# A change to a kernel

A Trainium2 kernel in raw Bass. Each change is traced through the code before it is run; then its result is given, and at the end why.

## The inputs

From the reference program:

~~~python
kernel_name = 'mk_xattn_ffn_d1_seqx_r8_2c93f0'
~~~

The reference program's inputs, by name, type and shape:

~~~text
x: float32 [16, 128, 256]
ctx_512: float32 [16, 128, 64]
L0_xattn_Wc: float32 [256, 256]
L0_xattn_bc: float32 [256]
L0_ffn_W1: float32 [1024, 256]
L0_ffn_b1: float32 [1024]
L0_ffn_W2: float32 [256, 1024]
L0_ffn_b2: float32 [256]
L0_ffn_s_act1: float32 [1]
L0_ffn_s_act2: float32 [1]
~~~

## The kernel

This version passes the check below. Parts that the changes do not touch are left out, as marked.

~~~python
import concourse.bass as bass
from concourse import mybir
from contextlib import ExitStack
def xattn_ffn(nc, x, ctx_512, Wc, bc, W1, b1, W2, b2, s_act1, s_act2, out):
    f32, bf16 = mybir.dt.float32, mybir.dt.bfloat16
    RMAX = bass.bass_isa.ReduceOp.max
    ALU, ACT, AX = mybir.AluOpType, mybir.ActivationFunctionType, mybir.AxisListType
    NB, S, D = x.shape
    DK = ctx_512.shape[2]
    F = W1.shape[0]
    H, G = 16, 4
    HD = D // H
    HG = H // G
    NH = H + G
    W = D + DK
    COMBO = 6
    KR = COMBO * HD
    KM = KR + 2
    DH = D // 128
    NF = F // 128
    RING = 4
    LAST = 4
    NG = 4
    BG = NB // NG
    TG = BG * S
    EPS = 1e-5
    MAGIC = 1.5 * 2.0 ** 23
    QMAX, QMIN, UMAX = 7.0, -8.0, 15.0
    IMAX = 2.0 ** 22
    es = ExitStack()
    with es:
        def sb(name, shape, dt):
            return es.enter_context(nc.sbuf_tensor(name, shape, dt))
        def sem(name):
            return es.enter_context(nc.semaphore(name))
        X = sb("X", [S, NB, D], f32)
        QK = sb("QK", [S, NB + 1, W], f32)
        X1 = sb("X1", [S, NB, D], f32)
        Y = sb("Y", [S, NB, D], bf16)
        PARTS = sb("PARTS", [S, 2, NH, COMBO, HD], bf16)
        REST = sb("REST", [S, 2, W], f32)
        QS = sb("QS", [KM, RING, H, S], bf16)
        KS = sb("KS", [KM, RING, G, S], bf16)
        NMAX = sb("NMAX", [S, 2, H], f32)
        NMP = sb("NMP", [S, 2, 2 * H], bf16)
        NMT = sb("NMT", [2 * H, 2, S], bf16)
        V1 = sb("V1", [S, 2, G, 32], f32)
        PR = sb("PR", [S, 2, G, HG * S], f32)
        OT = sb("OT", [128, HG * S], f32)
        RSUM = sb("RSUM", [S, H], f32)
        ON = sb("ON", [S, G, HG, HD], f32)
        ONT = sb("ONT", [128, DH, S], f32)
# ... lines 53 to 61 left out
        YA = sb("YA", [S, 2, D], f32)
        YB = sb("YB", [S, 2, D], f32)
        HALF = sb("HALF", [S, NB], f32)
        IDF = sb("IDF", [128, 128], f32)
        IDB = sb("IDB", [128, 128], bf16)
        MAG = sb("MAG", [128, 1], f32)
        BC = sb("BC", [S, D], f32)
        B2 = sb("B2", [S, D], f32)
        B2Q = sb("B2Q", [S, D], f32)
        B1 = sb("B1", [128, NF], f32)
        B1Q = sb("B1Q", [128, NF], f32)
        SA = sb("SA", [128, 2], f32)
        SC = sb("SC", [128, 16], f32)
        WCR = sb("WCR", [128, DH, D], f32)
        WCT = sb("WCT", [128, DH, D], f32)
        W1R = sb("W1R", [128, NF, D], f32)
        W2R = sb("W2R", [128, DH, F], f32)
        W1Q = sb("W1Q", [128, NF, D], bf16)
        W2Q = sb("W2Q", [128, DH, F], bf16)
        W1T = sb("W1T", [128, DH, F], bf16)
        W2T = sb("W2T", [128, NF, D], bf16)
        YT = sb("YT", [128, 2, DH, TG], bf16)
        HF = sb("HF", [128, 2, TG], f32)
        HM = sb("HM", [128, 2, TG], f32)
        HQ = sb("HQ", [128, 2, NF, TG], bf16)
        OUT = sb("OUT", [S, 2, BG, D], f32)
        TB1 = sb("TB1", [128, NF], f32)
        TB2 = sb("TB2", [S, D], f32)
        AMAX = sb("AMAX", [128, 2], f32)
        EPST = sb("EPST", [128, 1], f32)
        WARM = sb("WARM", [128, 1], f32)
        def bank(name):
            return es.enter_context(nc.psum_tensor(name, [128, 512], f32))
        P_MAX = [bank("P_MAX0"), bank("P_MAX1")]
        P_EXP = [bank("P_EXP0"), bank("P_EXP1")]
        P_QT = bank("P_QT")
        P_KT = bank("P_KT")
        P_AT = bank("P_AT")
        P_PJ = bank("P_PJ")
        P_H = [P_MAX[0], P_MAX[1], P_EXP[0]]
        P_O = [P_AT, P_PJ]
        P_YT = P_QT
        def as_bf16(t):
            return t[:, :].bitcast(bf16)
        x_in = [sem(f"x_in{c}") for c in range(5)]
        ctx_in = [sem(f"ctx_in{c}") for c in range(2)]
        bc_in, wc_in, w1_in, w2_in, small_in = sem("bc_in"), sem("wc_in"), sem("w1_in"), sem("w2_in"), sem("small_in")
        zeroed, consts_ready = sem("zeroed"), sem("consts_ready")
        ones_done = sem("ones_done")
        st1_done, mv1_done, ve1_done, rs1_done, q_done = (sem(n) for n in ("st1_done", "mv1_done", "ve1_done", "rs1_done", "q_done"))
        part1_done, rest_done, part2_done, part3_done = (sem(n) for n in ("part1_done", "rest_done", "part2_done", "part3_done"))
        xb_done, v1_done = sem("xb_done"), sem("v1_done")
        qt_done, qs0_done, qs1_done = sem("qt_done"), sem("qs0_done"), sem("qs1_done")
        kt_done, ks_done = sem("kt_done"), sem("ks_done")
        smax_done, max_done, nmp1_done, nmp2_done = sem("smax_done"), sem("max_done"), sem("nmp1_done"), sem("nmp2_done")
        nmt_done, nmts_done = sem("nmt_done"), sem("nmts_done")
        nm_row = [sem("nm_row0"), sem("nm_row1")]
        sexp_done, exp_done, at_done, ats_done = sem("sexp_done"), sem("exp_done"), sem("at_done"), sem("ats_done")
# ... lines 120 to 122 left out
        ya_done, yb_done, y_done = sem("ya_done"), sem("yb_done"), sem("y_done")
        wct_done, wcts_done = sem("wct_done"), sem("wcts_done")
        amax_done, amaxall_done, scales = sem("amax_done"), sem("amaxall_done"), sem("scales")
        wm_done, wq_done, wt_done, wts_done = sem("wm_done"), sem("wq_done"), sem("wt_done"), sem("wts_done")
        x1b_done, warm_done = sem("x1b_done"), sem("warm_done")
        yt_done, yts_done, h_done, relu_done, hm_done, hq_done = (sem(n) for n in ("yt_done", "yts_done", "h_done", "relu_done", "hm_done", "hq_done"))
        o_done, res_done = sem("o_done"), sem("res_done")
        out_sent = [sem("out_sent0"), sem("out_sent1")]
        CH = [(0, 1), (1, 4), (4, 8), (8, 12), (12, 16)]
        CC = [(0, 4), (4, 16)]
        AMX, AMA, RMX, SW, S1SW, RS1SW, CH_, S2SW, RS2SW, RSA1, RSA2 = 0, 1, 2, 4, 6, 7, 8, 9, 10, 11, 12
        QH, KH = slice(0, H), slice(H, NH)
        QSLOTS = {1: (QH, slice(0, 3)), 2: (QH, slice(3, 5)), 3: (QH, slice(5, 6))}
        KSLOTS = {1: (KH, slice(1, 6, 2)), 2: (KH, slice(0, 5, 4)), 3: (KH, slice(2, 3))}
        def static(b):
            return isinstance(b, int)
        def there(b, first=0, last=NB - 1):
            return not static(b) or first <= b <= last
        def wait(eng, s, value):
            if not static(value) or value > 0:
                eng.wait_ge(s, value)
        def pipeline(eng, step, head=None):
            head = head or (lambda it, u: None)
            for it in range(LAST):
                head(it, it)
                step(it, it)
            head(LAST, 0)
            with eng.Fori(LAST // RING, NB // RING) as k:
                for u in range(RING):
                    step(k * RING + u, u)
                    head(k * RING + u + 1, (u + 1) % RING)
            for it in range(NB, NB + LAST):
                step(it, it % RING)
                head(it + 1, (it + 1) % RING)
        def nm_rows(it, u, lag):
            return (it - u) * 16 + 32 * ((u - lag) // 2 + 1)
        block = es.enter_context(nc.Block())
        @block.sync
        def _(sp):
            def load_x(c):
                a, b = CH[c]
                sp.dma_start(X[:, a:b, :], x[a:b].rearrange("b s d -> s b d")).then_inc(x_in[c], 16)
            def load_ctx(c):
                a, b = CC[c]
                sp.dma_start(QK[:, a:b, D:W], ctx_512[a:b].rearrange("b s d -> s b d")).then_inc(ctx_in[c], 16)
            load_x(0)
            load_ctx(0)
            load_x(1)
            sp.dma_start(BC[:, :], bc.rearrange("(a n) -> a n", a=1).to_broadcast([S, D])).then_inc(bc_in, 16)
            load_x(2)
            sp.dma_start(WCR[:, :, :], Wc.rearrange("(j p) k -> p j k", p=128)).then_inc(wc_in, 16)
            load_ctx(1)
            load_x(3)
            sp.dma_start(W1R[:, :, :], W1.rearrange("(j p) k -> p j k", p=128)).then_inc(w1_in, 16)
            load_x(4)
            sp.dma_start(W2R[:, :, :], W2.rearrange("(j p) k -> p j k", p=128)).then_inc(w2_in, 16)
            with nc.allow_non_contiguous_dma(reason="1024 biases, one to a partition and tile"):
                sp.dma_start(B1[:, :], b1.rearrange("(j p) -> p j", p=128)).then_inc(small_in, 16)
            sp.dma_start(B2[:, :], b2.rearrange("(a n) -> a n", a=1).to_broadcast([S, D])).then_inc(small_in, 16)
            sp.dma_start(SA[:, 0:1], s_act1.rearrange("(a n) -> a n", a=1).to_broadcast([128, 1])).then_inc(small_in, 16)
            sp.dma_start(SA[:, 1:2], s_act2.rearrange("(a n) -> a n", a=1).to_broadcast([128, 1])).then_inc(small_in, 16)
            def step(it, u):
                b, r = it - 2, (u - 2) % RING
                if there(b):
                    sp.wait_ge(nmts_done, b + 1)
                    for part in range(2):
                        sp.dma_start(QS[KR + part:KR + part + 1, r, :, :],
                                     NMT[part * H:part * H + H, r % 2, :]).then_inc(nm_row[r % 2], 16)
            pipeline(sp, step)
            for n in range(NG):
                sp.wait_ge(res_done, BG * (n + 1))
                sp.dma_start(out[n * BG:(n + 1) * BG].rearrange("b s d -> s b d"),
                             OUT[:, n % 2, :, :]).then_inc(out_sent[n % 2], 16)
            sp.wait_ge(out_sent[0], 16 * (NG // 2))
            sp.wait_ge(out_sent[1], 16 * (NG // 2))
        @block.gpsimd
        def _(pool):
# ... lines 200 to 205 left out
            for t in (IDF, IDB):
                pool.affine_select(out=t[:, :], in_=t[:, :], compare_op=ALU.not_equal, fill=1.0, base=0,
                                   pattern=[[-1, 128]], channel_multiplier=1).then_inc(consts_ready, 1)
            def rstd1(c):
                a, b = CH[c]
                pool.wait_ge(mv1_done, b)
                pool.tensor_scalar(VE1[:, a:b], MV1[:, a:b, 1], EPS, float(HD), ALU.add, ALU.mult).then_inc(ve1_done, 1)
                pool.wait_ge(ve1_done, c + 1)
                pool.tensor_tensor(RS1[:, a:b], VE1[:, a:b], HALF[:, a:b], ALU.pow).then_inc(rs1_done, 1)
            rstd1(0)
            pool.memset(V1[:, :, :, HD:32], 0.0).then_inc(zeroed, 1)
            pool.wait_ge(zeroed, 5)
            pool.memset(V1[:, :, :, HD:HD + 1], 1.0).then_inc(v1_done, 1)
            rstd1(1)
            def rest(b, r):
                pool.wait_ge(part1_done, 2 * (b + 1))
                wait(pool, part3_done, 2 * (b - 1))
                pool.tensor_tensor(REST[:, r % 2, :].rearrange("p (h d) -> p h d", d=HD),
                                   QK[:, b, :].rearrange("p (h d) -> p h d", d=HD),
                                   PARTS[:, r % 2, :, 1, :], ALU.subtract).then_inc(rest_done, 1)
            def part3(b, r):
                pool.wait_ge(part2_done, 2 * (b + 1))
                rest_ = REST[:, r % 2, :].rearrange("p (h d) -> p h d", d=HD)
                for hs, slot in QSLOTS[3], KSLOTS[3]:
                    pool.tensor_tensor(PARTS[:, r % 2, hs, slot, :], rest_[:, hs, :].unsqueeze(2), PARTS[:, r % 2, hs, 4:5, :],
                                       ALU.subtract).then_inc(part3_done, 1)
            rest(0, 0)
            part3(0, 0)
            pool.wait_ge(bc_in, 16)
            def step(it, u):
                if static(it) and it + 2 < len(CH):
                    rstd1(it + 2)
                if static(it) and it == NB:
                    pool.wait_ge(amax_done, 2)
                    pool.partition_all_reduce(AMAX[:, :], SC[:, AMX:AMX + 2], 128, RMAX).then_inc(amaxall_done, 2)
                if there(it + 1, 0, NB):
                    rest(it + 1, (u + 1) % RING)
                if there(it):
                    pool.wait_ge(q_done, it + 1)
                    pool.tensor_tensor(X[:, it, :], X[:, it, :], BC[:, :], ALU.add).then_inc(xb_done, 1)
                if there(it - 2):
                    b, r = it - 2, (u - 2) % RING
                    wait(pool, at_done, b - 1)
                    pool.wait_ge(ctx_in[0 if static(b) and b < CC[0][1] else 1], 16)
                    pool.tensor_copy(V1[:, r % 2, :, 0:HD],
                                     QK[:, b, D:W].rearrange("p (g d) -> p g d", g=G)).then_inc(v1_done, 1)
                if there(it + 1, 0, NB):
                    part3(it + 1, (u + 1) % RING)
                if there(it - 4):
                    b, r = it - 4, (u - 4) % RING
                    pool.wait_ge(mv2_done, b + 1)
                    pool.tensor_tensor(VE2[:, r:r + 1], MV2[:, r, 1:2], EPST[:, :], ALU.add).then_inc(ve2_done, 1)
                    pool.wait_ge(ve2_done, b + 1)
                    pool.tensor_tensor(RS2[:, r:r + 1], VE2[:, r:r + 1], HALF[:, 0:1], ALU.pow).then_inc(rs2_done, 1)
                    if static(b) and b == 0:
                        pool.wait_ge(scales, 1)
                    pool.wait_ge(rs2_done, b + 1)
                    pool.tensor_tensor(RQ2[:, r:r + 1], RS2[:, r:r + 1], SC[:, RSA1:RSA1 + 1], ALU.mult).then_inc(rq2_done, 1)
# ... lines 264 to 269 left out
        def _(dve):
            vec = nc.vector
            vec.memset(KS[KR:KM, :, :, :], 1.0).then_inc(ones_done, 1)
            def stats1(c):
                a, b = CH[c]
                dve.wait_ge(x_in[c], 16)
                for i in range(a, b):
                    vec.bn_stats(ST1[:, i, :], X[:, i, :]).then_inc(st1_done, 1)
                for i in range(a, b):
                    dve.wait_ge(st1_done, i + 1)
                    vec.bn_aggr(MV1[:, i, :], ST1[:, i, :]).then_inc(mv1_done, 1)
            def norm1(c):
                a, b = CH[c]
                dve.wait_ge(rs1_done, c + 1)
                for i in range(a, b):
                    vec.tensor_scalar(QK[:, i, 0:D], X[:, i, :], MV1[:, i, 0:1], RS1[:, i:i + 1],
                                      ALU.subtract, ALU.mult).then_inc(q_done, 1)
            def small(ins, n):
                ins.then_inc(scales, 1)
                dve.wait_ge(scales, n)
            stats1(0)
            stats1(1)
            norm1(0)
            norm1(1)
            dve.wait_ge(small_in, 64)
            small(vec.reciprocal(SC[:, RSA1:RSA1 + 2], SA[:, 0:2]), 1)
            dve.wait_ge(wct_done, 1)
            vec.tensor_copy(WCT[:, :, :], P_PJ[:, :].rearrange("p (j n) -> p j n", j=DH)).then_inc(wcts_done, 1)
            def row_max(b, r, g):
                i = b * HG + g
                dve.wait_ge(smax_done, i + 1)
                if g == 0:
                    wait(dve, nmp2_done, b - 1)
                vec.tensor_reduce(NMAX[:, r % 2, g * HG:(g + 1) * HG],
                                  P_MAX[g % 2][:, :].rearrange("p (h t) -> p h t", t=S),
                                  AX.X, ALU.max, negate=True).then_inc(max_done, 1)
            def round_any(dst, src, n):
                small(vec.tensor_scalar(dst[0], src, IMAX, -IMAX, ALU.min, ALU.max), n)
                small(vec.tensor_tensor(dst[1], src, dst[0], ALU.subtract), n + 1)
                small(vec.tensor_scalar(dst[0], dst[0], MAGIC, MAGIC, ALU.add, ALU.subtract), n + 2)
                small(vec.tensor_tensor(dst[1], dst[1], dst[0], ALU.add), n + 3)
            def head(it, u):
                if there(it - 4):
                    b = it - 4
# ... lines 314 to 332 left out
            def step(it, u):
# ... lines 334 to 342 left out
                if there(it):
                    dve.wait_ge(kt_done, it + 1)
                    wait(dve, sexp_done, G * (it - RING + 1))
                    vec.tensor_copy(KS[0:KR, r, :, :], as_bf16(P_KT)[0:KR, 0:G * S].rearrange("p (g t) -> p g t", t=S)).then_inc(ks_done, 1)
                if there(it - 4):
                    b, r = it - 4, (u - 4) % RING
                    dve.wait_ge(proj_done, b + 1)
                    dve.wait_ge(xb_done, b + 1)
                    vec.tensor_tensor(X1[:, b, :], P_PJ[:, D:2 * D], X[:, b, :], ALU.add).then_inc(x1_done, 1)
                    dve.wait_ge(x1_done, b + 1)
                if there(it - 1):
                    row_max(it - 1, (u - 1) % RING, 2)
                if there(it - 4):
                    b, r = it - 4, (u - 4) % RING
                    vec.bn_stats(ST2[:, r, :], X1[:, b, :]).then_inc(st2_done, 1)
                    if not (static(it) and it == LAST):
                        wait(dve, y_done, b - RING + 1) if static(b) else None
                    dve.wait_ge(st2_done, b + 1)
                if there(it - 1):
                    row_max(it - 1, (u - 1) % RING, 3)
# ... lines 363 to 370 left out
                    vec.tensor_tensor(NMP[:, r % 2, H:2 * H], NMAX[:, r % 2, :], NMP[:, r % 2, 0:H],
                                      ALU.subtract).then_inc(nmp2_done, 1)
                if static(it):
                    if it + 2 < len(CH):
                        stats1(it + 2)
                        norm1(it + 2)
                    if it == 3:
                        vec.memset(QK[:, NB, :], 0.0).then_inc(q_done, 1)
                    if it == 1:
                        dve.wait_ge(w1_in, 16)
                        vec.tensor_reduce(SC[:, AMX:AMX + 1], W1R[:, :, :], AX.XY, ALU.max,
                                          apply_absolute_value=True).then_inc(amax_done, 1)
                    if it == 3:
                        dve.wait_ge(w2_in, 16)
                        vec.tensor_reduce(SC[:, AMX + 1:AMX + 2], W2R[:, :, :], AX.XY, ALU.max,
                                          apply_absolute_value=True).then_inc(amax_done, 1)
                    if it == NB:
                        weight_scales()
                    if it == NB + 1:
                        biases()
                    if it in (NB + 1, NB + 2):
                        w = it - NB - 1
                        dve.wait_ge(wm_done, w + 1)
                        src, dst = ((W1R, W1Q), (W2R, W2Q))[w]
                        vec.tensor_scalar(dst[:, :, :], src[:, :, :], MAGIC, 1.0, ALU.subtract, ALU.mult).then_inc(wq_done, 1)
            def weight_scales():
                dve.wait_ge(amaxall_done, 2)
                small(vec.reciprocal(SC[:, RMX:RMX + 2], AMAX[:, :]), 2)
                small(vec.tensor_scalar(SC[:, RMX:RMX + 2], SC[:, RMX:RMX + 2], QMAX, 1.0, ALU.mult, ALU.mult), 3)
                small(vec.tensor_scalar(SC[:, SW:SW + 2], AMAX[:, :], 1.0 / QMAX, 1.0, ALU.mult, ALU.mult), 4)
                small(vec.tensor_tensor(SC[:, S1SW:S1SW + 1], SA[:, 0:1], SC[:, SW:SW + 1], ALU.mult), 5)
                small(vec.tensor_tensor(SC[:, S2SW:S2SW + 1], SA[:, 1:2], SC[:, SW + 1:SW + 2], ALU.mult), 6)
                small(vec.reciprocal(SC[:, RS1SW:RS1SW + 1], SC[:, S1SW:S1SW + 1]), 7)
                small(vec.reciprocal(SC[:, RS2SW:RS2SW + 1], SC[:, S2SW:S2SW + 1]), 8)
                small(vec.tensor_tensor(SC[:, CH_:CH_ + 1], SC[:, S1SW:S1SW + 1], SC[:, RSA2:RSA2 + 1], ALU.mult), 9)
            def biases():
                small(vec.tensor_scalar(B1[:, :], B1[:, :], SC[:, RS1SW:RS1SW + 1], 1.0, ALU.mult, ALU.mult), 10)
                round_any((TB1[:, :], B1Q[:, :]), B1[:, :], 11)
                small(vec.tensor_scalar(B1Q[:, :], B1Q[:, :], 2.0 ** 31, -2.0 ** 31, ALU.min, ALU.max), 15)
                small(vec.tensor_scalar(B1Q[:, :], B1Q[:, :], SC[:, CH_:CH_ + 1], 1.0, ALU.mult, ALU.mult), 16)
                small(vec.tensor_scalar(B2[:, :], B2[:, :], SC[:, RS2SW:RS2SW + 1], 1.0, ALU.mult, ALU.mult), 17)
                round_any((TB2[:, :], B2Q[:, :]), B2[:, :], 18)
                small(vec.tensor_scalar(B2Q[:, :], B2Q[:, :], 2.0 ** 31, -2.0 ** 31, ALU.min, ALU.max), 22)
                small(vec.tensor_scalar(B2Q[:, :], B2Q[:, :], SC[:, S2SW:S2SW + 1], 1.0, ALU.mult, ALU.mult), 23)
            pipeline(dve, step, head)
            def quantise(n, f):
                i = n * NF + f
                dve.wait_ge(relu_done, i + 1)
                wait(dve, hq_done, i - 1)
                vec.tensor_scalar(HM[:, i % 2, :], HF[:, i % 2, :], UMAX, MAGIC, ALU.min, ALU.add).then_inc(hm_done, 1)
                dve.wait_ge(hm_done, i + 1)
                if f == 0:
                    wait(dve, o_done, BG * (n - 1))
                vec.tensor_scalar(HQ[:, n % 2, f, :], HM[:, i % 2, :], MAGIC, 1.0, ALU.subtract, ALU.mult).then_inc(hq_done, 1)
            def result(n, s):
                b = n * BG + s
                dve.wait_ge(o_done, b + 1)
                dve.wait_ge(x1b_done, b + 1)
                if s == 0 and n >= 2:
                    dve.wait_ge(out_sent[n % 2], 16 * (n // 2))
                vec.scalar_tensor_tensor(out=OUT[:, n % 2, s, :], in0=P_O[s % 2][:, 0:D], scalar=SC[:, S2SW:S2SW + 1],
                                         in1=X1[:, b, :], op0=ALU.mult, op1=ALU.add).then_inc(res_done, 1)
            for n in range(NG + 1):
                for f in range(NF):
                    if n < NG:
                        quantise(n, f)
                    if n >= 1 and f % 2 == 1:
                        result(n - 1, f // 2)
        @block.scalar
        def _(act):
            sc = nc.scalar
            def part1(b, r):
                act.wait_ge(q_done, b + 1)
                act.wait_ge(ctx_in[0 if static(b) and b < CC[0][1] else 1], 16)
                wait(act, qt_done, 2 * (b - 1))
                wait(act, kt_done, b - 1)
                spread(QK[:, b, :], r, 1, part1_done)
            def spread(value, r, part, done):
                value = value.rearrange("p (h d) -> p h d", d=HD)
                for hs, slots in QSLOTS[part], KSLOTS[part]:
                    to = PARTS[:, r % 2, hs, slots, :]
                    sc.copy(to, value[:, hs, :].unsqueeze(2).to_broadcast(list(to.shape))).then_inc(done, 1)
            def part2(b, r):
                act.wait_ge(rest_done, b + 1)
                spread(REST[:, r % 2, :], r, 2, part2_done)
            def exps(b, r, gs):
                for g in gs:
                    act.wait_ge(sexp_done, G * b + g + 1)
                    if g == 0:
                        wait(act, at_done, b - 1)
                    sc.activation(PR[:, r % 2, g, :], P_EXP[g % 2][:, :], ACT.Exp).then_inc(exp_done, 1)
# ... lines 462 to 465 left out
            def step(it, u):
                if there(it - 4):
                    b = it - 4
                    act.wait_ge(at_done, b + 1)
                    wait(act, back_done, b)
                    sc.copy(OT[:, :], P_AT[:, :]).then_inc(ats_done, 1)
                if there(it - 3):
                    exps(it - 3, (u - 3) % RING, (0, 1))
                if there(it - 2):
                    b, r = it - 2, (u - 2) % RING
                    act.wait_ge(nmt_done, b + 1)
                    wait(act, nm_row[r % 2], nm_rows(it, u, 4))
                    sc.copy(NMT[:, r % 2, :], as_bf16(P_KT)[0:2 * H, 0:S]).then_inc(nmts_done, 1)
                if there(it + 1, 0, NB):
                    part1(it + 1, (u + 1) % RING)
                if there(it - 3):
                    exps(it - 3, (u - 3) % RING, (2, 3))
                if there(it - 4):
                    b = it - 4
                    act.wait_ge(ont_done, b + 1)
                    wait(act, proj_done, b)
                    sc.copy(ONT[:, :, :], P_PJ[:, 0:D].rearrange("p (j s) -> p j s", j=DH)).then_inc(onts_done, 1)
                if there(it + 1, 0, NB):
                    part2(it + 1, (u + 1) % RING)
                if there(it):
                    r = u % RING
                    act.wait_ge(qt_done, 2 * it + 2)
                    wait(act, sexp_done, G * (it - RING + 1))
                    sc.copy(QS[0:KR, r, H // 2:H, :],
                            as_bf16(P_QT)[0:KR, :].rearrange("p (h s) -> p h s", s=S)).then_inc(qs1_done, 1)
                if static(it) and it in (NB, NB + 1):
                    w = it - NB
                    act.wait_ge(scales, 9)
                    t = (W1R, W2R)[w]
                    sc.activation(t[:, :, :], t[:, :, :], ACT.Identity, bias=MAG[:, 0:1],
                                  scale=SC[:, RMX + w:RMX + w + 1]).then_inc(wm_done, 1)
            pipeline(act, step)
            for w in range(2):
                for j in range(2):
                    i = 2 * w + j
                    act.wait_ge(wt_done, i + 1)
                    src = as_bf16(P_MAX[j])[:, :]
                    if w == 0:
                        sc.copy(W1T[:, j, :], src).then_inc(wts_done, 1)
                    else:
                        sc.copy(W2T[:, j * NF // 2:(j + 1) * NF // 2, :],
                                src.rearrange("p (f k) -> p f k", k=D)).then_inc(wts_done, 1)
            def turned(n):
                act.wait_ge(yt_done, n + 1)
                wait(act, h_done, NF * (n - 1))
                sc.copy(YT[:, n % 2, :, :], as_bf16(P_YT)[:, :].rearrange("p (j s) -> p j s", j=DH)).then_inc(yts_done, 1)
            turned(0)
            act.wait_ge(scales, 23)
            for n in range(NG):
                for f in range(NF):
                    i = n * NF + f
                    act.wait_ge(h_done, i + 1)
                    wait(act, hm_done, i - 1)
                    sc.activation(HF[:, i % 2, :], P_H[i % 3][:, :], ACT.Relu, bias=B1Q[:, f:f + 1],
                                  scale=SC[:, CH_:CH_ + 1]).then_inc(relu_done, 1)
                    if f == 4 and n + 1 < NG:
                        turned(n + 1)
        @block.tensor
        def _(pe):
            mm, tr = nc.tensor.matmul, nc.tensor.transpose
            def q_turn(b, r, half):
                for j in range(H // 2):
                    last = tr(as_bf16(P_QT)[0:KR, j * S:(j + 1) * S],
                              PARTS[:, r % 2, half * (H // 2) + j, :, :].rearrange("p c d -> p (c d)"), IDB[:, :])
                last.then_inc(qt_done, 1)
            def k_turn(b, r):
                for g in range(G):
                    last = tr(as_bf16(P_KT)[0:KR, g * S:(g + 1) * S],
                              PARTS[:, r % 2, H + g, :, :].rearrange("p c d -> p (c d)"), IDB[:, :])
                last.then_inc(kt_done, 1)
            def scores_max(b, r, g):
                i = HG * b + g
                wait(pe, max_done, i - 1)
                for hh in range(HG):
                    last = mm(P_MAX[g % 2][:, hh * S:(hh + 1) * S], QS[0:KR, r, g * HG + hh, :], KS[0:KR, r, g, :],
                              start=True, stop=True)
                last.then_inc(smax_done, 1)
            def scores_exp(b, r, g):
                i = HG * b + g
                wait(pe, exp_done, i - 1)
                mm(P_EXP[g % 2][:, :], KS[:, r, g, :], QS[:, r, g * HG:(g + 1) * HG, :],
                   start=True, stop=True).then_inc(sexp_done, 1)
            pe.wait_ge(consts_ready, 3)
            pe.wait_ge(wc_in, 16)
            for j in range(DH):
                for m in range(DH):
                    last = tr(P_PJ[:, j * D + m * 128:j * D + (m + 1) * 128], WCR[:, m, j * 128:(j + 1) * 128], IDF[:, :])
            last.then_inc(wct_done, 1)
            def step(it, u):
                b1_, b2_, b3_, b4_ = (it - l for l in (1, 2, 3, 4))
                r1, r2, r3, r4 = ((u - l) % RING for l in (1, 2, 3, 4))
# ... lines 562 to 567 left out
                if there(b4_):
                    pe.wait_ge(ats_done, b4_ + 1)
                    for hh in range(HG):
                        last = tr(P_AT[:, hh * S:(hh + 1) * S], OT[:, hh * S:(hh + 1) * S], IDF[:, :])
                    last.then_inc(back_done, 1)
                if there(b1_):
                    pe.wait_ge(ks_done, b1_ + 1)
# ... lines 575 to 588 left out
                if there(b4_):
                    pe.wait_ge(on_done, b4_ + 1)
                    wait(pe, x1_done, b4_)
                    if static(b4_) and b4_ == 0:
                        pe.wait_ge(wcts_done, 1)
                    on = ON[:, :, :, :].rearrange("p g h d -> p (g h d)")
                    for j in range(DH):
                        last = tr(P_PJ[:, j * S:(j + 1) * S], on[:, j * 128:(j + 1) * 128], IDF[:, :])
                    last.then_inc(ont_done, 1)
                if there(it):
                    wait(pe, nmts_done, it - 1)
                    k_turn(it, u)
                    pe.wait_ge(qs0_done, it + 1)
                    q_turn(it, u, 1)
                if there(b4_):
                    pe.wait_ge(onts_done, b4_ + 1)
                    for j in range(DH):
                        last = mm(P_PJ[:, D:2 * D], ONT[:, j, :], WCT[:, j, :], start=(j == 0), stop=(j == DH - 1))
                    last.then_inc(proj_done, 1)
                if there(b1_):
                    pe.wait_ge(qs1_done, b1_ + 1)
                    for g in (2, 3):
                        scores_max(b1_, r1, g)
                if there(b3_):
                    pe.wait_ge(exp_done, G * (b3_ + 1))
                    pe.wait_ge(v1_done, b3_ + 2)
                    wait(pe, on_done, b3_)
                    for g in range(G):
                        last = mm(P_AT[32 * g:32 * (g + 1), :], V1[:, r3 % 2, g, :], PR[:, r3 % 2, g, :],
                                  start=True, stop=True, tile_position=(0, 32 * g))
                    last.then_inc(at_done, 1)
                if static(it) and it in (NB + 2, NB + 3):
                    weights(it - NB - 2)
            def weights(w):
                pe.wait_ge(wq_done, w + 1)
                for j in range(2):
                    wait(pe, wts_done, 2 * w + j - 1)
                    if w == 0:
                        pe.wait_ge(max_done, HG * NB)
                    for m in range(NF):
                        if w == 0:
                            src = W1Q[:, m, j * 128:(j + 1) * 128]
                        else:
                            f, dh = j * NF // 2 + m // DH, m % DH
                            src = W2Q[:, dh, f * 128:(f + 1) * 128]
                        last = tr(as_bf16(P_MAX[j])[:, m * 128:(m + 1) * 128], src, IDB[:, :])
                    last.then_inc(wt_done, 1)
            pipeline(pe, step)
            def turn(n):
                pe.wait_ge(y_done, BG * (n + 1))
                wait(pe, yts_done, n)
                for j in range(DH):
                    for s in range(BG):
                        last = tr(as_bf16(P_YT)[:, (j * BG + s) * S:(j * BG + s + 1) * S],
                                  Y[:, n * BG + s, j * 128:(j + 1) * 128], IDB[:, :])
                last.then_inc(yt_done, 1)
            def hidden(n, f):
                i = n * NF + f
                wait(pe, relu_done, i - 2)
                for j in range(DH):
                    last = mm(P_H[i % 3][:, :], W1T[:, j, f * 128:(f + 1) * 128], YT[:, n % 2, j, :],
                              start=(j == 0), stop=(j == DH - 1))
                last.then_inc(h_done, 1)
            def output(n, s):
                b = n * BG + s
                wait(pe, res_done, b - 1)
                for f in range(NF):
                    if s == 0:
                        pe.wait_ge(hq_done, n * NF + f + 1)
                    last = mm(P_O[s % 2][:, 0:D], HQ[:, n % 2, f, s * S:(s + 1) * S], W2T[:, f, :],
                              start=(f == 0), stop=(f == NF - 1))
                last.then_inc(o_done, 1)
            pe.wait_ge(qs1_done, NB)
            turn(0)
            pe.wait_ge(wts_done, 4)
            pe.wait_ge(exp_done, G * NB)
            pe.wait_ge(x1_done, NB)
            for n in range(NG + 1):
                if n < NG:
                    pe.wait_ge(yts_done, n + 1)
                for f in range(NF):
                    if n < NG:
                        hidden(n, f)
                    if f == 2 and n + 1 < NG:
                        turn(n + 1)
# ... lines 674 to 676 left out
_INS = ['x', 'ctx_512', 'L0_xattn_Wc', 'L0_xattn_bc', 'L0_ffn_W1', 'L0_ffn_b1', 'L0_ffn_W2', 'L0_ffn_b2',
        'L0_ffn_s_act1', 'L0_ffn_s_act2']
def kernel(**inputs):
# ... lines 680 to 685 left out
    for name in _INS:
        a = _np.ascontiguousarray(inputs[name])
        arrays[f"in_{name}"] = a
        args.append(nc.dram_tensor(f"in_{name}", a.shape, _mybir.dt.from_np(a.dtype), kind="ExternalInput").ap())
    out = nc.dram_tensor("out_x", inputs['x'].shape, _mybir.dt.float32, kind="ExternalOutput").ap()
# ... lines 691 to 694 left out
~~~

## The check

Each version is built for the chip and then run in the instruction-level simulator with its race detector on. The run must end, and the outputs must be finite and agree with the reference within bounds. A version can fail by a data race, a semaphore race, a deadlock, NaN or inf, wrong values, a read of memory that it has not written, or a refusal by the build. The simulator fills memory that was never written with NaN and refuses most reads of bytes that still belong to an earlier tile.

## Change 1, to the kernel above

~~~diff
--- before.py
+++ after.py
@@ -18,6 +18,7 @@
     KM = KR + 2
     DH = D // 128
     NF = F // 128
+    AR = 2
     RING = 4
     LAST = 4
     NG = 4
@@ -98,14 +99,15 @@
         P_KT = bank("P_KT")
         P_AT = bank("P_AT")
         P_PJ = bank("P_PJ")
-        P_H = [P_MAX[0], P_MAX[1], P_EXP[0]]
+        P_W = [P_PJ, P_QT, P_MAX[0], P_MAX[1]]
+        P_H = [P_MAX[0], P_MAX[1], P_KT]
         P_O = [P_AT, P_PJ]
         P_YT = P_QT
         def as_bf16(t):
             return t[:, :].bitcast(bf16)
         x_in = [sem(f"x_in{c}") for c in range(5)]
         ctx_in = [sem(f"ctx_in{c}") for c in range(2)]
-        bc_in, wc_in, w1_in, w2_in, small_in = sem("bc_in"), sem("wc_in"), sem("w1_in"), sem("w2_in"), sem("small_in")
+        bc_in, wc_in, w1_in, w2_in, sa_in, bias_in = (sem(n) for n in ("bc_in", "wc_in", "w1_in", "w2_in", "sa_in", "bias_in"))
         zeroed, consts_ready = sem("zeroed"), sem("consts_ready")
         ones_done = sem("ones_done")
         st1_done, mv1_done, ve1_done, rs1_done, q_done = (sem(n) for n in ("st1_done", "mv1_done", "ve1_done", "rs1_done", "q_done"))
@@ -128,6 +130,7 @@
         yt_done, yts_done, h_done, relu_done, hm_done, hq_done = (sem(n) for n in ("yt_done", "yts_done", "h_done", "relu_done", "hm_done", "hq_done"))
         o_done, res_done = sem("o_done"), sem("res_done")
         out_sent = [sem("out_sent0"), sem("out_sent1")]
+        AHEAD = {NB + 1: (0, 1), NB + 2: (2, 3, 4), NB + 3: (5, 6, 7)}
         CH = [(0, 1), (1, 4), (4, 8), (8, 12), (12, 16)]
         CC = [(0, 4), (4, 16)]
         AMX, AMA, RMX, SW, S1SW, RS1SW, CH_, S2SW, RS2SW, RSA1, RSA2 = 0, 1, 2, 4, 6, 7, 8, 9, 10, 11, 12
@@ -168,19 +171,19 @@
             load_x(0)
             load_ctx(0)
             load_x(1)
+            load_x(2)
+            sp.dma_start(W1R[:, :, :], W1.rearrange("(j p) k -> p j k", p=128)).then_inc(w1_in, 16)
             sp.dma_start(BC[:, :], bc.rearrange("(a n) -> a n", a=1).to_broadcast([S, D])).then_inc(bc_in, 16)
-            load_x(2)
+            sp.dma_start(SA[:, 0:1], s_act1.rearrange("(a n) -> a n", a=1).to_broadcast([128, 1])).then_inc(sa_in, 16)
+            sp.dma_start(SA[:, 1:2], s_act2.rearrange("(a n) -> a n", a=1).to_broadcast([128, 1])).then_inc(sa_in, 16)
+            load_x(3)
+            sp.dma_start(W2R[:, :, :], W2.rearrange("(j p) k -> p j k", p=128)).then_inc(w2_in, 16)
+            load_ctx(1)
+            load_x(4)
             sp.dma_start(WCR[:, :, :], Wc.rearrange("(j p) k -> p j k", p=128)).then_inc(wc_in, 16)
-            load_ctx(1)
-            load_x(3)
-            sp.dma_start(W1R[:, :, :], W1.rearrange("(j p) k -> p j k", p=128)).then_inc(w1_in, 16)
-            load_x(4)
-            sp.dma_start(W2R[:, :, :], W2.rearrange("(j p) k -> p j k", p=128)).then_inc(w2_in, 16)
+            sp.dma_start(B2[:, :], b2.rearrange("(a n) -> a n", a=1).to_broadcast([S, D])).then_inc(bias_in, 16)
             with nc.allow_non_contiguous_dma(reason="1024 biases, one to a partition and tile"):
-                sp.dma_start(B1[:, :], b1.rearrange("(j p) -> p j", p=128)).then_inc(small_in, 16)
-            sp.dma_start(B2[:, :], b2.rearrange("(a n) -> a n", a=1).to_broadcast([S, D])).then_inc(small_in, 16)
-            sp.dma_start(SA[:, 0:1], s_act1.rearrange("(a n) -> a n", a=1).to_broadcast([128, 1])).then_inc(small_in, 16)
-            sp.dma_start(SA[:, 1:2], s_act2.rearrange("(a n) -> a n", a=1).to_broadcast([128, 1])).then_inc(small_in, 16)
+                sp.dma_start(B1[:, :], b1.rearrange("(j p) -> p j", p=128)).then_inc(bias_in, 16)
             def step(it, u):
                 b, r = it - 2, (u - 2) % RING
                 if there(b):
@@ -216,7 +219,6 @@
             pool.memset(V1[:, :, :, HD:32], 0.0).then_inc(zeroed, 1)
             pool.wait_ge(zeroed, 5)
             pool.memset(V1[:, :, :, HD:HD + 1], 1.0).then_inc(v1_done, 1)
-            rstd1(1)
             def rest(b, r):
                 pool.wait_ge(part1_done, 2 * (b + 1))
                 wait(pool, part3_done, 2 * (b - 1))
@@ -230,12 +232,13 @@
                     pool.tensor_tensor(PARTS[:, r % 2, hs, slot, :], rest_[:, hs, :].unsqueeze(2), PARTS[:, r % 2, hs, 4:5, :],
                                        ALU.subtract).then_inc(part3_done, 1)
             rest(0, 0)
+            rstd1(1)
             part3(0, 0)
             pool.wait_ge(bc_in, 16)
             def step(it, u):
                 if static(it) and it + 2 < len(CH):
                     rstd1(it + 2)
-                if static(it) and it == NB:
+                if static(it) and it == AR:
                     pool.wait_ge(amax_done, 2)
                     pool.partition_all_reduce(AMAX[:, :], SC[:, AMX:AMX + 2], 128, RMAX).then_inc(amaxall_done, 2)
                 if there(it + 1, 0, NB):
@@ -288,13 +291,9 @@
                 ins.then_inc(scales, 1)
                 dve.wait_ge(scales, n)
             stats1(0)
+            norm1(0)
             stats1(1)
-            norm1(0)
             norm1(1)
-            dve.wait_ge(small_in, 64)
-            small(vec.reciprocal(SC[:, RSA1:RSA1 + 2], SA[:, 0:2]), 1)
-            dve.wait_ge(wct_done, 1)
-            vec.tensor_copy(WCT[:, :, :], P_PJ[:, :].rearrange("p (j n) -> p j n", j=DH)).then_inc(wcts_done, 1)
             def row_max(b, r, g):
                 i = b * HG + g
                 dve.wait_ge(smax_done, i + 1)
@@ -355,8 +354,6 @@
                 if there(it - 4):
                     b, r = it - 4, (u - 4) % RING
                     vec.bn_stats(ST2[:, r, :], X1[:, b, :]).then_inc(st2_done, 1)
-                    if not (static(it) and it == LAST):
-                        wait(dve, y_done, b - RING + 1) if static(b) else None
                     dve.wait_ge(st2_done, b + 1)
                 if there(it - 1):
                     row_max(it - 1, (u - 1) % RING, 3)
@@ -371,28 +368,46 @@
                     vec.tensor_tensor(NMP[:, r % 2, H:2 * H], NMAX[:, r % 2, :], NMP[:, r % 2, 0:H],
                                       ALU.subtract).then_inc(nmp2_done, 1)
                 if static(it):
-                    if it + 2 < len(CH):
+                    if 1 <= it <= 3:
+                        norm1(it + 1)
+                    if it <= 2:
                         stats1(it + 2)
-                        norm1(it + 2)
                     if it == 3:
                         vec.memset(QK[:, NB, :], 0.0).then_inc(q_done, 1)
+                    if it == 0:
+                        dve.wait_ge(sa_in, 32)
+                        small(vec.reciprocal(SC[:, RSA1:RSA1 + 2], SA[:, 0:2]), 1)
+                    if it in (0, 1):
+                        dve.wait_ge((w1_in, w2_in)[it], 16)
+                        vec.tensor_reduce(SC[:, AMX + it:AMX + it + 1], (W1R, W2R)[it][:, :, :], AX.XY, ALU.max,
+                                          apply_absolute_value=True).then_inc(amax_done, 1)
                     if it == 1:
-                        dve.wait_ge(w1_in, 16)
-                        vec.tensor_reduce(SC[:, AMX:AMX + 1], W1R[:, :, :], AX.XY, ALU.max,
-                                          apply_absolute_value=True).then_inc(amax_done, 1)
-                    if it == 3:
-                        dve.wait_ge(w2_in, 16)
-                        vec.tensor_reduce(SC[:, AMX + 1:AMX + 2], W2R[:, :, :], AX.XY, ALU.max,
-                                          apply_absolute_value=True).then_inc(amax_done, 1)
-                    if it == NB:
+                        dve.wait_ge(wct_done, 1)
+                        vec.tensor_copy(WCT[:, :, :], P_PJ[:, :].rearrange("p (j n) -> p j n", j=DH)).then_inc(wcts_done, 1)
+                    if it == AR:
                         weight_scales()
-                    if it == NB + 1:
-                        biases()
-                    if it in (NB + 1, NB + 2):
-                        w = it - NB - 1
+                    if it in (3, NB):
+                        w = int(it == NB)
                         dve.wait_ge(wm_done, w + 1)
                         src, dst = ((W1R, W1Q), (W2R, W2Q))[w]
                         vec.tensor_scalar(dst[:, :, :], src[:, :, :], MAGIC, 1.0, ALU.subtract, ALU.mult).then_inc(wq_done, 1)
+                    if it == 3:
+                        w_out(0)
+                    if it == NB:
+                        biases()
+                        w_out(1)
+                    for f in AHEAD.get(it, ()):
+                        quantise(0, f)
+            def w_out(w):
+                for j in range(2):
+                    i = 2 * w + j
+                    dve.wait_ge(wt_done, i + 1)
+                    src = as_bf16(P_W[i])[:, :]
+                    if w == 0:
+                        vec.tensor_copy(W1T[:, j, :], src).then_inc(wts_done, 1)
+                    else:
+                        vec.tensor_copy(W2T[:, j * NF // 2:(j + 1) * NF // 2, :],
+                                        src.rearrange("p (f k) -> p f k", k=D)).then_inc(wts_done, 1)
             def weight_scales():
                 dve.wait_ge(amaxall_done, 2)
                 small(vec.reciprocal(SC[:, RMX:RMX + 2], AMAX[:, :]), 2)
@@ -412,7 +427,6 @@
                 round_any((TB2[:, :], B2Q[:, :]), B2[:, :], 18)
                 small(vec.tensor_scalar(B2Q[:, :], B2Q[:, :], 2.0 ** 31, -2.0 ** 31, ALU.min, ALU.max), 22)
                 small(vec.tensor_scalar(B2Q[:, :], B2Q[:, :], SC[:, S2SW:S2SW + 1], 1.0, ALU.mult, ALU.mult), 23)
-            pipeline(dve, step, head)
             def quantise(n, f):
                 i = n * NF + f
                 dve.wait_ge(relu_done, i + 1)
@@ -430,9 +444,10 @@
                     dve.wait_ge(out_sent[n % 2], 16 * (n // 2))
                 vec.scalar_tensor_tensor(out=OUT[:, n % 2, s, :], in0=P_O[s % 2][:, 0:D], scalar=SC[:, S2SW:S2SW + 1],
                                          in1=X1[:, b, :], op0=ALU.mult, op1=ALU.add).then_inc(res_done, 1)
+            pipeline(dve, step, head)
             for n in range(NG + 1):
                 for f in range(NF):
-                    if n < NG:
+                    if (n or f > max(AHEAD[NB + LAST - 1])) and n < NG:
                         quantise(n, f)
                     if n >= 1 and f % 2 == 1:
                         result(n - 1, f // 2)
@@ -478,6 +493,9 @@
                     sc.copy(NMT[:, r % 2, :], as_bf16(P_KT)[0:2 * H, 0:S]).then_inc(nmts_done, 1)
                 if there(it + 1, 0, NB):
                     part1(it + 1, (u + 1) % RING)
+                if static(it):
+                    for f in AHEAD.get(it, ())[:1]:
+                        relu(0, f)
                 if there(it - 3):
                     exps(it - 3, (u - 3) % RING, (2, 3))
                 if there(it - 4):
@@ -493,36 +511,34 @@
                     wait(act, sexp_done, G * (it - RING + 1))
                     sc.copy(QS[0:KR, r, H // 2:H, :],
                             as_bf16(P_QT)[0:KR, :].rearrange("p (h s) -> p h s", s=S)).then_inc(qs1_done, 1)
-                if static(it) and it in (NB, NB + 1):
-                    w = it - NB
+                if static(it) and it in (AR, AR + 1):
+                    w = it - AR
                     act.wait_ge(scales, 9)
                     t = (W1R, W2R)[w]
                     sc.activation(t[:, :, :], t[:, :, :], ACT.Identity, bias=MAG[:, 0:1],
                                   scale=SC[:, RMX + w:RMX + w + 1]).then_inc(wm_done, 1)
-            pipeline(act, step)
-            for w in range(2):
-                for j in range(2):
-                    i = 2 * w + j
-                    act.wait_ge(wt_done, i + 1)
-                    src = as_bf16(P_MAX[j])[:, :]
-                    if w == 0:
-                        sc.copy(W1T[:, j, :], src).then_inc(wts_done, 1)
-                    else:
-                        sc.copy(W2T[:, j * NF // 2:(j + 1) * NF // 2, :],
-                                src.rearrange("p (f k) -> p f k", k=D)).then_inc(wts_done, 1)
+                if static(it) and it == NB:
+                    turned(0)
+                if static(it):
+                    for f in AHEAD.get(it, ())[1:]:
+                        relu(0, f)
             def turned(n):
                 act.wait_ge(yt_done, n + 1)
                 wait(act, h_done, NF * (n - 1))
                 sc.copy(YT[:, n % 2, :, :], as_bf16(P_YT)[:, :].rearrange("p (j s) -> p j s", j=DH)).then_inc(yts_done, 1)
-            turned(0)
-            act.wait_ge(scales, 23)
+            def relu(n, f):
+                i = n * NF + f
+                act.wait_ge(h_done, i + 1)
+                if i == 0:
+                    act.wait_ge(scales, 23)
+                wait(act, hm_done, i - 1)
+                sc.activation(HF[:, i % 2, :], P_H[i % 3][:, :], ACT.Relu, bias=B1Q[:, f:f + 1],
+                              scale=SC[:, CH_:CH_ + 1]).then_inc(relu_done, 1)
+            pipeline(act, step)
             for n in range(NG):
                 for f in range(NF):
-                    i = n * NF + f
-                    act.wait_ge(h_done, i + 1)
-                    wait(act, hm_done, i - 1)
-                    sc.activation(HF[:, i % 2, :], P_H[i % 3][:, :], ACT.Relu, bias=B1Q[:, f:f + 1],
-                                  scale=SC[:, CH_:CH_ + 1]).then_inc(relu_done, 1)
+                    if n or f > max(AHEAD[NB + LAST - 1]):
+                        relu(n, f)
                     if f == 4 and n + 1 < NG:
                         turned(n + 1)
         @block.tensor
@@ -551,11 +567,6 @@
                 mm(P_EXP[g % 2][:, :], KS[:, r, g, :], QS[:, r, g * HG:(g + 1) * HG, :],
                    start=True, stop=True).then_inc(sexp_done, 1)
             pe.wait_ge(consts_ready, 3)
-            pe.wait_ge(wc_in, 16)
-            for j in range(DH):
-                for m in range(DH):
-                    last = tr(P_PJ[:, j * D + m * 128:j * D + (m + 1) * 128], WCR[:, m, j * 128:(j + 1) * 128], IDF[:, :])
-            last.then_inc(wct_done, 1)
             def step(it, u):
                 b1_, b2_, b3_, b4_ = (it - l for l in (1, 2, 3, 4))
                 r1, r2, r3, r4 = ((u - l) % RING for l in (1, 2, 3, 4))
@@ -595,6 +606,9 @@
                     for j in range(DH):
                         last = tr(P_PJ[:, j * S:(j + 1) * S], on[:, j * 128:(j + 1) * 128], IDF[:, :])
                     last.then_inc(ont_done, 1)
+                if static(it):
+                    for f in AHEAD.get(it, ())[:1]:
+                        hidden(0, f)
                 if there(it):
                     wait(pe, nmts_done, it - 1)
                     k_turn(it, u)
@@ -617,13 +631,27 @@
                         last = mm(P_AT[32 * g:32 * (g + 1), :], V1[:, r3 % 2, g, :], PR[:, r3 % 2, g, :],
                                   start=True, stop=True, tile_position=(0, 32 * g))
                     last.then_inc(at_done, 1)
-                if static(it) and it in (NB + 2, NB + 3):
-                    weights(it - NB - 2)
+                if static(it) and it == 1:
+                    pe.wait_ge(wc_in, 16)
+                    for j in range(DH):
+                        for m in range(DH):
+                            last = tr(P_PJ[:, j * D + m * 128:j * D + (m + 1) * 128],
+                                      WCR[:, m, j * 128:(j + 1) * 128], IDF[:, :])
+                    last.then_inc(wct_done, 1)
+                if static(it) and it == NB:
+                    turn(0)
+                if static(it) and it in (3, NB):
+                    weights(int(it == NB))
+                if static(it):
+                    for f in AHEAD.get(it, ())[1:]:
+                        hidden(0, f)
             def weights(w):
                 pe.wait_ge(wq_done, w + 1)
                 for j in range(2):
-                    wait(pe, wts_done, 2 * w + j - 1)
                     if w == 0:
+                        pe.wait_ge(wcts_done, 1)
+                        pe.wait_ge(qs1_done, 4)
+                    else:
                         pe.wait_ge(max_done, HG * NB)
                     for m in range(NF):
                         if w == 0:
@@ -631,12 +659,13 @@
                         else:
                             f, dh = j * NF // 2 + m // DH, m % DH
                             src = W2Q[:, dh, f * 128:(f + 1) * 128]
-                        last = tr(as_bf16(P_MAX[j])[:, m * 128:(m + 1) * 128], src, IDB[:, :])
+                        last = tr(as_bf16(P_W[2 * w + j])[:, m * 128:(m + 1) * 128], src, IDB[:, :])
                     last.then_inc(wt_done, 1)
-            pipeline(pe, step)
             def turn(n):
                 pe.wait_ge(y_done, BG * (n + 1))
                 wait(pe, yts_done, n)
+                if n == 0:
+                    pe.wait_ge(qs1_done, NB)
                 for j in range(DH):
                     for s in range(BG):
                         last = tr(as_bf16(P_YT)[:, (j * BG + s) * S:(j * BG + s + 1) * S],
@@ -645,6 +674,11 @@
             def hidden(n, f):
                 i = n * NF + f
                 wait(pe, relu_done, i - 2)
+                if i == 0:
+                    pe.wait_ge(yts_done, 1)
+                    pe.wait_ge(wts_done, 4)
+                if i == 2:
+                    pe.wait_ge(nmts_done, NB)
                 for j in range(DH):
                     last = mm(P_H[i % 3][:, :], W1T[:, j, f * 128:(f + 1) * 128], YT[:, n % 2, j, :],
                               start=(j == 0), stop=(j == DH - 1))
@@ -658,16 +692,13 @@
                     last = mm(P_O[s % 2][:, 0:D], HQ[:, n % 2, f, s * S:(s + 1) * S], W2T[:, f, :],
                               start=(f == 0), stop=(f == NF - 1))
                 last.then_inc(o_done, 1)
-            pe.wait_ge(qs1_done, NB)
-            turn(0)
-            pe.wait_ge(wts_done, 4)
-            pe.wait_ge(exp_done, G * NB)
+            pipeline(pe, step)
             pe.wait_ge(x1_done, NB)
             for n in range(NG + 1):
                 if n < NG:
                     pe.wait_ge(yts_done, n + 1)
                 for f in range(NF):
-                    if n < NG:
+                    if (n or f > max(AHEAD[NB + LAST - 1])) and n < NG:
                         hidden(n, f)
                     if f == 2 and n + 1 < NG:
                         turn(n + 1)
~~~

### Trace

**Step 1. The hunks in order.**
- Names: `AR = 2`; `P_W = [P_PJ, P_QT, P_MAX[0], P_MAX[1]]`; `P_H[2]` becomes `P_KT`; `small_in` splits into `sa_in` and `bias_in`; `AHEAD` covers it=17, 18, 19.
- SP: loads reordered. SA twice on `sa_in`, B2 and B1 on `bias_in`.
- Pool: `rstd1(1)` goes after `rest(0, 0)`; the all-reduce moves from it=16 to it=2.
- DVE prologue: `norm1(0)` earlier; the `small_in` wait, the reciprocal and the WCT copy leave.
- DVE step: a `y_done` wait goes; norm1/stats1 are reordered; W1/W2 maxima at it=0, 1; WCT copy at 1; scales at 2; W1Q at 3, W2Q at 16; `w_out`; `biases()` at 16; early `quantise`.
- ACT: rounding at it=2, 3; weight copies leave; `turned(0)` at 16; `relu` split out.
- PE: Wc transposes at it=1; `turn(0)` at 16; `weights` at 3 and 16; early `hidden`; waits moved.

**Step 2. Sizes.** CH ends at 16, so NB=16. A bank of 512 f32 holds DH*D, so D=256 and DH=2. HD=16, KR=96, NF=8, BG=4. A bank viewed as bf16 is 1024 wide, which is eight 128-column transposes, so every `P_W` entry fits. No SBUF tensor is added.

**Step 3. Early loads and statistics: does the prologue deadlock?** `norm1(0)` needs `rs1_done` 1, from Pool's `rstd1(0)`, which needs `mv1_done` 1 from `stats1(0)`. `rest(0,0)` needs ACT's `part1(0)`, which needs `q_done` 1, already produced. `rstd1(1)` needs `mv1_done` 4, from `stats1(1)`, which does not depend on it.
Pool step 0 begins with `rstd1(2)`, needing `mv1_done` 8 from DVE's `stats1(2)` at the end of it=0. DVE step 0 needs `kt_done` 1, for which PARTS(0) exists. At it=1, `norm1(2)` needs `rs1_done` 3 (Pool step 0), then `stats1(3)` feeds Pool step 1. At it=2, `norm1(3)` needs `rs1_done` 4 and `stats1(4)` gives 16 for `rstd1(4)`. At it=3, `norm1(4)` needs 5. The `q_done` total is 16 before the memset makes it 17. The chain advances.

**Step 4. Scales chain.** DVE gives `amax_done` 1 at it=0 and 2 at it=1. Pool step 2 waits 2 and gives `amaxall_done` 2. `weight_scales()` at DVE it=2 waits for that and runs the `small` values 2 to 9, following value 1 from it=0, where `sa_in` reaches 32. ACT at it=2 and 3 waits `scales` 9 before writing W1R and W2R, so both maxima have been read. Numbers agree.

**Step 5. WCT.** PE at it=1 waits `wc_in`, writes P_PJ, gives `wct_done`. DVE waits it at it=1 and gives `wcts_done`. `weights(0)` waits `wcts_done` 1 before writing P_PJ. P_PJ has no other early writer, since projection starts at b4_=0, it=4.

**Step 6. weights(0) at it=3, banks P_PJ and P_QT.** PE waits `wq_done` 1 and `qs1_done` 4, so ACT's read of half 1 of iteration 3 is over; half 0 was covered by `qs0_done` 4. DVE reads P_PJ and then P_QT in `w_out(0)`, giving `wts_done` 1 and 2.
What stops PE from writing these banks next? For P_PJ, the step 4 transposes of ON wait `on_done` 1. The line incrementing it is left out, so that order is not shown in print.
For P_QT, the next writer is `q_turn(4, 0, 0)`. Its guard is in left-out lines that the diff does not touch. Only `hidden` for i=0 waits on `wts_done` now, at it=17. PARTS(4) needs ACT's `part2(4)`, issued in ACT step 3 before the `qs1_done` 4 copy, and Pool's `part3(4)` in Pool step 3; neither depends on `w_out(0)`. The visible sources give no order between DVE's P_QT read and `q_turn(4)`. A likely conflict on a PSUM bank, but the deciding guard is unseen.

**Step 7. The split of `small_in`.** The removed line `dve.wait_ge(small_in, 64)` covered four DMAs: B1, B2 and both SA columns. Its replacement is `dve.wait_ge(sa_in, 32)`, for SA alone. Who waits for B1 and B2?
The writes are `sp.dma_start(B2[:, :], ...).then_inc(bias_in, 16)` and the same for B1. The first reader is `small(vec.tensor_scalar(B1[:, :], B1[:, :], SC[:, RS1SW:RS1SW + 1], ...), 10)` in `biases()`, called at it=16. The printed `biases` opens straight with that line, and its only changed neighbourhood is the removed `pipeline` call at its end. The call site is `if it == NB: biases()` with nothing ahead except `wm_done` and the W2Q write. `bias_in` occurs in the diff only in its creation and the two increments. Left-out unchanged lines cannot wait on a name that did not exist before.

**Step 8. Could another wait order it indirectly?** SP issues B2 and B1 last, after Wc. DVE knows through `wct_done` that Wc landed, but that says nothing of later DMAs. SP's own pipeline waits `nmts_done` and issues NMT rows later; their `nm_row` completion proves issue of the B1 load. The Trainium skill's DMA page states that completion is not FIFO per issuing engine and that only the full semaphore count shows that all data landed. The accesses to B1 (read and overwritten in place) and to B2 (values 17 onwards) have no wait on `bias_in` before them. In time the loads probably land long before it=16, so values may be right. ACT's `relu` reads B1Q behind `scales` 23.

**Step 9. Remaining places.** `turn(0)` at it=16: waits `y_done` 4 and `qs1_done` 16, so P_QT is free of ACT; half-0 reads were waited by PE. `weights(1)` writes P_MAX after `max_done` 64. `hidden(0,0)` waits `yts_done` 1 and `wts_done` 4, so P_MAX[0] has been drained. `hidden(0,2)` writes P_KT at it=18 after `nmts_done` 16; ACT makes that in its step 17. `hidden(0,4)` needs `relu_done` 2, `relu(0,4)` needs `hm_done` 3, and `quantise` runs 2, 3, 4 in DVE step 18: no cycle. The final loops skip exactly f=0..7 of n=0. P_O is reached after `x1_done` 16; P_AT's last reader precedes it through the projection chain.

**Step 10. Weighing.** The B1/B2 loads lose their own wait on every schedule. The P_QT reuse at it=4 comes earlier in time, though it rests partly on unseen lines. No deadlock or illegal operand was found. The forecast is a data race report.

Verdict before the run: it fails with a data race (chance of passing: 3 in 100).

### Result

The version failed with a data race.

~~~text
PsumBankConflict: PSUM bank conflict (core 0): DVE READ(P_QT) and the earlier PE WRITE(P_QT) both use PSUM bank 4, partitions 0-31, and nothing orders them: the earlier instruction is PE instruction #177 and engine DVE is only synchronized with PE instructions through #158.
Prior Instruction I-1991 :  PE Matmult out=[dt.bfloat16@P_QT_set+384:[[1024, 96], [1, 128]]] in=[dt.bfloat16@IDB_set:[[128, 128], [1, 128]], dt.bfloat16@PARTS_set+288:[[3840, 128], [1, 96]]] start_tensor_calc=True stop_tensor_calc=True is_transpose=True tile_size=(128, 128) tile_position=(0, 0) 
Current Instruction I-605 : DVE TensorCopy wait:S[wt_done]>=2 out=[dt.bfloat16@W1T_set+1024:[[2048, 128], [1, 1024]]] in=[dt.bfloat16@P_QT_set:[[1024, 128], [1, 1024]]]  update:S[wts_done]++1
~~~

## Trying a fix

Step 6 found it: DVE's second `w_out(0)` copy, after `wt_done` 2, reads P_QT beside PE instruction #177, likely in `q_turn(4, 0, 0)`. PE must await `wts_done` 2 after `weights(0)`. Steps 7 and 8's missing `bias_in` wait is mended too.

~~~diff
--- before.py
+++ after.py
@@ -420,4 +420,5 @@
                 small(vec.tensor_tensor(SC[:, CH_:CH_ + 1], SC[:, S1SW:S1SW + 1], SC[:, RSA2:RSA2 + 1], ALU.mult), 9)
             def biases():
+                dve.wait_ge(bias_in, 32)
                 small(vec.tensor_scalar(B1[:, :], B1[:, :], SC[:, RS1SW:RS1SW + 1], 1.0, ALU.mult, ALU.mult), 10)
                 round_any((TB1[:, :], B1Q[:, :]), B1[:, :], 11)
@@ -643,4 +644,6 @@
                 if static(it) and it in (3, NB):
                     weights(int(it == NB))
+                    if it == 3:
+                        pe.wait_ge(wts_done, 2)
                 if static(it):
                     for f in AHEAD.get(it, ())[1:]:
~~~

The wait stands at the end of PE's static step 3, so every later write to P_PJ or P_QT follows both DVE copies. Those copies need only `wt_done` 1 and 2, already issued, so no cycle arises. Two loads bring `bias_in` to 32, and neither depends on DVE. The remaining risk is a second fault hidden by the first, among the early `hidden`, `relu` and `quantise` calls or in lines left out. Chance of passing: 85 in 100.

The patched version passed the check.

The run confirms that the `wts_done` wait orders the P_QT pair; the patched version was not run on a chip. The patch cures the fault. PE cannot go on to step 4 before both copies end. The same wait right before the next `q_turn` would order the P_QT pair too, but that call is in lines left out. The message's offsets fit it: column 384 of P_QT with offset 288 of PARTS is the fourth head, in the first of the two PARTS buffers, as in `q_turn(4, 0, 0)`. The need of the `bias_in` wait is not proven by a run.

## Why change 1 failed

The deciding rule, from the message, is that two engines may not touch one PSUM bank and quadrant unordered; the Trainium skill's PSUM page says that a collision on a chip raises an error and returns wrong reads. A late copy would also take batch 4's transposes as W1T. Before the change `weights` used P_MAX at NB+2 and NB+3, and PE waited `wts_done` 4 before `hidden`. After it, P_QT is lent at it=3 and PE waits for no `wts_done` value before its next write there. The order is missing on a chip too, so a chip could be harmed (not run).

The trace in hindsight. Step 10 ranked the bias loads first and the P_QT reuse second. The result names P_QT, which step 6 had found but left resting partly on an unseen guard; the result settles that the guard does not order the pair.

The failing run reported DVE's copy of it=3 against a later PE write, while `biases()` comes at it=16, and the patched version already has the `bias_in` wait. So neither run shows whether the checker would have reported the bias loads.

Step 6's P_PJ doubt rests on a left-out `on_done` line; the message does not name it, and the added `wts_done` wait covers that bank too.

To carry over. When a PSUM bank that a software pipeline reuses is lent to a one-time transpose inside that pipeline, find the bank's next writer and check that it is ordered after the copy that takes the borrowed data out, by that copy's semaphore or by a chain of waits that follows it, not only that the borrower waits for the earlier readers.
